# A change to a kernel

A Trainium2 kernel in raw Bass. Each change is traced through the code before it is run; then its result is given, and at the end why.

## The inputs

The reference program's inputs, by name, type and shape:

~~~text
x: float32 [16, 64, 256]
ctx_512: float32 [16, 64, 64]
L0_xattn_Wq: float32 [2048, 256]
L0_xattn_w_kc_q: float32 [16, 128, 192]
L0_xattn_w_kc_kv: float32 [16, 128, 64]
L0_xattn_W_qr: float32 [16, 192, 64]
L0_xattn_W_kr: float32 [16, 64, 64]
L0_xattn_Wo: float32 [256, 2048]
L0_ffn_router_w: float32 [16, 256]
L0_ffn_expert_bias: float32 [16]
L0_ffn_gate_proj: float32 [16, 256, 224]
L0_ffn_up_proj: float32 [16, 256, 224]
L0_ffn_down_proj: float32 [16, 224, 256]
~~~

## The kernel

This version passes the check below. Parts that the changes do not touch are left out, as marked.

~~~python
from contextlib import ExitStack
import numpy as np
import concourse.bass as bass
from concourse import mybir
F32 = mybir.dt.float32
F16 = mybir.dt.float16
I32 = mybir.dt.int32
U32 = mybir.dt.uint32
ALU = mybir.AluOpType
ACT = mybir.ActivationFunctionType
AX = mybir.AxisListType
P = 128
B, S, D = 16, 64, 256
L, DC = 64, 64
H, K, CQ, R = 16, 128, 192, 64
E, F, TOPK = 16, 224, 4
T = B * S // P
IC = D // P
FH = F // 2
# ... lines 20 to 22 left out
XR = D + E
NT = (B * S * TOPK - E) // P + E
UN = 4
# ... lines 26 to 29 left out
C_IDN, C_ROPE_C, C_ROPE_S, C_HALF, C_IOTA, C_STEP, C_UPTO, C_G, C_TRI, C_END = (
    int(v) for v in np.cumsum([0, P, DC, DC, 2, P, T, E * E, 1, P]))
def build(nc, x, ctxd, const, wqrp, wkrb, kcqT_a, kcqp_b, wq, kckv, woT, rwT, bias, wgu, wd, out):
    with ExitStack() as es:
        def sb(name, shape, dt=F32):
            return es.enter_context(nc.sbuf_tensor(name, shape, dt))
        def sem(name):
            return es.enter_context(nc.semaphore(name))
        X = sb("X", [P, T, D])
        XN = sb("XN", [P, T, D])
        XNT = sb("XNT", [P, IC, T * P])
        KVD = sb("KVD", [P, B, DC])
        CN = sb("CN", [P, C_END])
        IDN = CN[:, C_IDN:C_IDN + P]
# ... lines 44 to 51 left out
        KR = sb("KR", [P, B, DC])
        KVT = sb("KVT", [P, B, L])
        QREG = sb("QREG", [P, H * CQ])
        WQR = QREG[:, NP * CQ:].rearrange("p (q c) -> p q c", q=NP)
        WKR = sb("WKR", [P, NP, P])
        WORK = sb("WORK", [P, 2 * H * K])
        KCA = WORK[:, 0:H * K].rearrange("p (h k) -> p h k", h=H)
        KCB = WORK[:, H * K:H * K + NP * K].rearrange("p (q k) -> p q k", q=NP)
        KT1 = WORK[:, H * K + NP * K:].rearrange("p (b d) -> p b d", d=DC)
        STAGE = sb("STAGE", [P, 2 * H * D])
        WQ = STAGE[:, 0:H * D].rearrange("p (h i) -> p h i", h=H)
        WO = STAGE[:, H * D:].rearrange("p (h i) -> p h i", h=H)
        WD = STAGE[0:FH, :].rearrange("p (e c i) -> p e c i", e=E, c=2)
        KCKV = sb("KCKV", [P, H, DC])
        CA = sb("CA", [P, H, DC])
        CB = sb("CB", [P, NP, 2, DC])
        EK = sb("EK", [P, H, DC])
        M = sb("M", [P, IC, H, DC])
        N = sb("N", [P, NP, D])
        GQ = QREG[:, 0:NP * P].rearrange("p (q n) -> p q n", q=NP)
        PR = WORK[:, 0:1024].rearrange("p (b q l) -> p b q l", b=2, q=NP)
        PT = WORK[:, 1024:2048].rearrange("p (b n) -> p b n", b=2)
        CT = WORK[:, 2048:3072].rearrange("p (q n) -> p q n", q=NP)
# ... lines 75 to 86 left out
        XE = sb("XE", [P, XR])
        XN2 = XE[:, 0:D]
        XN2C = sb("XN2C", [P, IC, P])
        RW = sb("RW", [P, IC, E])
        BI = sb("BI", [P, E])
        LG = sb("LG", [P, E])
        M8 = sb("M8", [P, 8])
        I8 = sb("I8", [P, 8], U32)
        I4F = sb("I4F", [P, TOPK])
        D4 = sb("D4", [P, TOPK])
        W4 = sb("W4", [P, TOPK])
        S4 = sb("S4", [P, 1])
        R4 = sb("R4", [P, 1])
        OH = sb("OH", [P, TOPK, E])
        OW = sb("OW", [P, TOPK, E])
        OR = sb("OR", [P, TOPK, E])
        MT = sb("MT", [P, E], F16)
        IOTAH = sb("IOTAH", [P, P], F16)
        TRI = sb("TRI", [P, P], F16)
        ONES = sb("ONES", [P, P], F16)
        RUN = sb("RUN", [P, E])
        RK = sb("RK", [P, E])
        RK4 = sb("RK4", [P, TOPK])
        RI4 = sb("RI4", [P, TOPK], I32)
        J4 = sb("J4", [P, TOPK], I32)
        S4I = sb("S4I", [P, TOPK], I32)
        S4F = sb("S4F", [P, TOPK])
        EJ4 = sb("EJ4", [P, TOPK])
        TOK = sb("TOK", [P, 1])
        OHS = sb("OHS", [P, TOPK, P], F16)
        VEJ = sb("VEJ", [P, TOPK, P], F16)
        CMP = sb("CMP", [P, E, T])
        TE = sb("TE", [P, E])
        TR = sb("TR", [P, E])
        CUM = sb("CUM", [P, E, E])
        CI = sb("CI", [P, E])
# ... lines 123 to 129 stand in the diff
        SLOT = sb("SLOT", [P, NG * UN + AHEAD + BEHIND, 2], U32)
        IDX = sb("IDX", [P, UN, 2], U32)
        XG = XN[:, 0:5, :].rearrange("p t i -> p (t i)")[:, 0:UN * XR].rearrange("p (u i) -> p u i", u=UN)
        XGT = XN[:, 5:7, :].rearrange("p t (c n) -> p t c n", c=IC)
        YW = WORK[:, 0:UN * D].rearrange("p (u i) -> p u i", u=UN)
        WC = sb("WC", [P, UN])
        ZERO = sb("ZERO", [P, D])
        WGU = sb("WGU", [P, E, IC, 2 * F])
        SG = WORK[:, 3072:3072 + 2 * F].rearrange("p (b f) -> p b f", b=2)
        AC = WORK[:, 3584:3584 + 2 * F].rearrange("p (b f) -> p b f", b=2)
        ACT_T = CA[0:FH, :, :].rearrange("p h d -> p (h d)")[:, 0:4 * P].rearrange("p (b c n) -> p b c n", b=2, c=2)
        bank = [es.enter_context(nc.psum_tensor(f"bank{i}", [P, 512], F32)) for i in range(8)]
        ld = {n: sem(f"ld_{n}") for n in ("x0", "x1", "kv", "const", "qr0", "qr1", "kc0", "kc1", "wq0", "wq1", "wq2", "wq3",
                                          "kckv", "wo0", "wo1", "router", "wgu", "wd")}
        setup = sem("setup")
        ln_stats, ln_aggr, ln_eps, ln_rstd, ln_done = (sem(n) for n in ("ln_stats", "ln_aggr", "ln_eps", "ln_rstd", "ln_done"))
        ropa, ropc = sem("rope_products"), sem("rope_done")
        xt_done, xt_evac = sem("xt_done"), sem("xt_evac")
        kvt_done, kvt_evac = sem("kvt_done"), sem("kvt_evac")
        cb_zero, c_done, c_evac = sem("cb_zero"), sem("c_done"), sem("c_evac")
        ek_done, ek_evac = sem("ek_done"), sem("ek_evac")
        m_done, m_evac = sem("m_done"), sem("m_evac")
        n_done, n_evac = sem("n_done"), sem("n_evac")
        g_done, g_evac = sem("g_done"), sem("g_evac")
        s_done, max_done, exp_done = sem("s_done"), sem("max_done"), sem("exp_done")
        rcp_done, norm_done = sem("rcp_done"), sem("norm_done")
        pt_done, pt_evac = sem("pt_done"), sem("pt_evac")
        ctx_done, ctx_evac = sem("ctx_done"), sem("ctx_evac")
        out_done, x1_done = sem("out_done"), sem("x1_done")
        l2_stats, l2_aggr, l2_eps, l2_rstd, l2_done = (sem(n) for n in ("l2_stats", "l2_aggr", "l2_eps", "l2_rstd", "l2_done"))
        xt2_done, xt2_evac = sem("xt2_done"), sem("xt2_evac")
        ej_done, tok_done, rk_read = sem("ej_done"), sem("tok_done"), sem("rk_read")
# ... lines 162 to 168 stand in the diff
        xg_done, xg_evac = sem("xg_done"), sem("xg_evac")
        scaled, added, merged = sem("scaled"), [sem("added_even"), sem("added_odd")], sem("merged")
        gu_done, silu_done, act_done = sem("gu_done"), sem("silu_done"), sem("act_done")
        at_done, at_evac = sem("at_done"), sem("at_evac")
        y_done, wc_done, spread = sem("y_done"), sem("wc_done"), sem("spread_step")
        rows = nc.dram_tensor("rows", (B * S, XR), F32, kind="Internal").ap()
        odd = nc.dram_tensor("odd", (B * S, D), F32, kind="Internal").ap()
        def nth_gather(q, j):
            return 16 * (q + j // UN + 1)
        def nth_add(q, j):
            return 16 * (UN // 2 * q + j // 2 + 1)
        def no_tile(t):
            return isinstance(t, int) and not 0 <= t < T
        def outside(g):
            return isinstance(g, int) and g < 0
        def experts(engine, g, n, least=0, most=E - 1):
            _, e = nc.values_load_multi_w_load_instructions(
                TAB[0:1, bass.ds(g, n)], engines=(engine,), min_val=least, max_val=most,
                skip_runtime_bounds_check_because="the table is made of minima with E - 1 and of a count of tiles")
            return list(e)
        def tiles_used(engine):
            return experts(engine, P - 1, 1, B * S * TOPK // P, NT)[0]
        def positive(n):
            return not isinstance(n, int) or n > 0
        block = es.enter_context(nc.Block())
        @block.sync
        def _(sp):
# ... lines 196 to 198 left out
            for g in range(2):
                part(WQR, wqrp, g, 4).then_inc(ld[f"qr{g}"], 16)
            for g in range(2):
                part(KCA, kcqT_a, g, 8).then_inc(ld[f"kc{g}"], 16)
                part(KCB, kcqp_b, g, 4).then_inc(ld[f"kc{g}"], 16)
            for g in range(4):
                part(WQ, wq, g, 4).then_inc(ld[f"wq{g}"], 16)
            sp.dma_start(KCKV[:, :, :], kckv).then_inc(ld["kckv"], 16)
            for g in range(2):
                part(WO, woT, g, 8).then_inc(ld[f"wo{g}"], 16)
            sp.dma_start(RW[:, :, :], rwT).then_inc(ld["router"], 16)
            sp.dma_start(BI[:, :], bias).then_inc(ld["router"], 16)
            sp.dma_start(WGU[:, :, :, :], wgu).then_inc(ld["wgu"], 16)
            sp.wait_ge(m_done, 4)
            sp.wait_ge(n_done, 4)
            sp.dma_start(WD, wd).then_inc(ld["wd"], 16)
            sp.wait_ge(setup, 2)
            sp.dma_start(odd.rearrange("(t p) i -> p t i", p=P), ZERO[:, :].unsqueeze(1).to_broadcast([P, T, D])).then_inc(zeroed, 16)
            def store(t):
                if not no_tile(t):
                    sp.wait_ge(x1_done, t + 1)
                    sp.dma_start(out[bass.ts(t, P), :], X[:, bass.ds(t, 1), :].rearrange("p a i -> p (a i)")).then_inc(x1_stored, 16)
                    sp.wait_ge(l2_done, t + 1)
                    sp.dma_start(rows[bass.ts(t, P), 0:D], XE[:, 0:D]).then_inc(row_stored, 16)
                if not no_tile(t - 1):
                    sp.wait_ge(wt_done, t)
                    sp.dma_start(rows[bass.ts(t - 1, P), D:XR], XE[:, D:XR]).then_inc(weight_stored, 16)
# ... lines 226 to 230 left out
        def _(gp):
# ... lines 232 to 235 left out
            for u in range(2):
                gp.wait_ge(ln_eps, u + 1)
                h = slice(T // 2 * u, T // 2 * (u + 1))
                gp.tensor_tensor(RSTD[:, h], VE[:, h], MH[:, :].to_broadcast([P, T // 2]), ALU.pow).then_inc(ln_rstd, 1)
            gp.wait_ge(ld["kv"], 16)
            gp.wait_ge(ld["const"], 16)
            hd = DC // 2
            for lo in (0, hd):
                src = hd - lo
                gp.tensor_tensor(KT1[:, :, lo:lo + hd], KVD[:, :, src:src + hd],
                                 RS[:, lo:lo + hd].unsqueeze(1).to_broadcast([P, B, hd]), ALU.mult).then_inc(ropa, 1)
            gp.wait_ge(ropc, 1)
            def rstd2(t):
                if no_tile(t):
# ... lines 250 to 258 left out
            gp.wait_ge(tab_ready, 2)
            used = tiles_used(mybir.EngineType.Pool)
            gp.wait_ge(slots_ready, 1)
            def met(*waits):
                waits = [(s, n if isinstance(n, int) else gp.to_reg(n)) for s, n in waits if positive(n)]
# ... lines 264 to 274 left out
            def add(q, j, rows_of):
# ... lines 276 to 279 left out
                gp.indirect_dma_start(out=out if j % 2 == 0 else odd,
                                      out_offset=bass.IndirectOffsetOnAxis(ap=rows_of, axis=0),
                                      in_=YW[:, j % UN, :], in_offset=None, bounds_check=B * S - 1, oob_is_err=False,
                                      compute_op=ALU.add).then_inc(added[j % 2], 16)
            for j in range(AHEAD):
                gather(0, j, SLOT[:, j, 0:1])
            def steps(q, ks):
                for k in ks:
                    gather(q, k + AHEAD, IDX[:, k, 0:1])
                    add(q, k - BEHIND, IDX[:, k, 1:2])
            def tail(q, k):
                for j in (k, k + 1):
                    met((idx_ready, UN * q + j + 1))
                    add(q, j - BEHIND, IDX[:, j % UN, 1:2])
                met(*((added[j % 2], nth_add(q, j - BEHIND)) for j in (k, k + 1)))
                gp.dma_start(out.rearrange("(p t) i -> p (t i)", p=P), odd.rearrange("(p t) i -> p (t i)", p=P),
                             accum_op=ALU.add, max_dma_last_dim=8 * D * 4).then_inc(merged, 16)
# ... lines 297 to 305 left out
        def _(act):
            def evac(dst, src):
                return act.activation(dst, src, ACT.Copy)
# ... lines 309 to 311 left out
            for g in range(2):
                part(WKR, wkrb, g, 4).then_inc(ld[f"qr{g}"], 16)
            for g in range(2):
                part(X, x, g, 4).then_inc(ld[f"x{g}"], 16)
            act.dma_start(CN[:, :], const).then_inc(ld["const"], 16)
            act.dma_start(KVD[:, :, :], ctxd).then_inc(ld["kv"], 16)
            def rotated(g):
                act.wait_ge(c_done, g + 1)
                evac(CA[:, 4 * g:4 * g + 4, :], bank[g][:, 0:256].rearrange("p (h d) -> p h d", h=4)).then_inc(c_evac, 1)
                act.wait_ge(cb_zero, 1)
                for u, lo in enumerate(HALVES):
                    evac(CB[lo, 2 * g:2 * g + 2, u, :],
                         bank[g][lo, 2 * P:2 * P + 2 * DC].rearrange("p (q d) -> p q d", q=2)).then_inc(c_evac, 1)
            def compressed(g):
                act.wait_ge(ek_done, g + 1)
                evac(EK[:, 4 * g:4 * g + 4, :],
                     bank[4 + g][:, 0:256].rearrange("p (h d) -> p h d", h=4)).then_inc(ek_evac, 1)
            def absorbed(g):
                act.wait_ge(m_done, g + 1)
                evac(M[:, :, 4 * g:4 * g + 4, :],
                     bank[g][:, :].rearrange("p (c h d) -> p c h d", c=IC, h=4)).then_inc(m_evac, 1)
            def inputs(g):
                act.wait_ge(xt_done, g + 1)
                evac(XNT[:, :, 2 * g * P:(2 * g + 2) * P],
                     bank[4 + g][:, :].rearrange("p (c n) -> p c n", c=IC)).then_inc(xt_evac, 1)
# ... lines 337 to 344 left out
            def queries(t, g):
                if no_tile(t):
                    return
                act.wait_ge(g_done, 2 * t + g + 1)
                if positive(t):
                    act.wait_ge(s_done, 2 * t)
                evac(GQ[:, 4 * g:4 * g + 4, :], bank[g][:, :].rearrange("p (q n) -> p q n", q=4)).then_inc(g_evac, 1)
            def exp(t, b):
                if no_tile(t):
                    return
                act.wait_ge(max_done, 2 * t + b + 1)
                if positive(t):
                    act.wait_ge(pt_done, 2 * t + b - 1)
                for q in range(NP):
                    to = q if b == 0 else q ^ 1
                    act.activation(PR[:, b, to, :], bank[2 + b][:, q * L:(q + 1) * L], ACT.Exp, bias=NM[:, b, q:q + 1],
                                   accum_out=SM[:, b, to:to + 1]).then_inc(exp_done, 1)
            def pt(t, b):
                if no_tile(t):
                    return
                act.wait_ge(pt_done, 2 * t + b + 1)
                if positive(t):
                    act.wait_ge(ctx_done, 2 * t)
                evac(PT[:, b, :], bank[2 + b][:, :]).then_inc(pt_evac, 1)
            def latent(t, b):
                if no_tile(t):
                    return
                act.wait_ge(ctx_done, 2 * t + 2)
                if positive(t):
                    act.wait_ge(out_done, t)
                to = CT[:, :, 64 * b:64 * b + 64].rearrange("p (j r) s -> p j r s", r=2)
                if b:
                    to = to[:, :, ::-1, :]
                evac(to, bank[4 + b][:, :].rearrange("p (j r s) -> p j r s", j=NP // 2, r=2)).then_inc(ctx_evac, 1)
            def xt2(t):
                if no_tile(t):
                    return
# ... lines 382 to 388 stand in the diff
                act.wait_ge(rt, 6 * t + 2)
                act.activation(D4[:, :], D4[:, :], ACT.Exp, accum_out=S4[:, :]).then_inc(top_exp, 1)
# ... lines 391 to 398 stand in the diff
                queries(i + 1, 1)
                latent(i, 0)
                latent(i, 1)
            queries(0, 0)
            queries(0, 1)
            for i in range(T + 2):
                step(i)
            act.wait_ge(tab_ready, 2)
            used = tiles_used(mybir.EngineType.Activation)
            act.wait_ge(slots_ready, 2)
            def index(q, k):
                g = UN * q + k
                n = nth_add(q, k - UN - BEHIND)
                if positive(n):
                    act.wait_ge(added[k % 2], n)
                act.activation(IDX[:, k % UN, :], SLOT[:, bass.ds(g + AHEAD, 1), :].rearrange("p a i -> p (a i)"),
                               ACT.Copy).then_inc(idx_ready, 1)
            def rows_t(q, j):
                g = UN * q + j
                if outside(g):
                    return
                act.wait_ge(xg_done, g + 1)
                if positive(g - 1):
                    act.wait_ge(gu_done, g - 1)
                evac(XGT[:, j % 2, :, :], bank[j % 2][:, 0:IC * P].rearrange("p (c n) -> p c n", c=IC)).then_inc(xg_evac, 1)
            def silu(q, j):
# ... lines 425 to 428 left out
                if positive(g - 1):
                    act.wait_ge(act_done, g - 1)
                act.activation(SG[:, j % 2, :], bank[2 + j % 2][:, 0:F], ACT.Silu).then_inc(silu_done, 1)
            def act_t(q, j):
# ... lines 433 to 436 left out
                if positive(g - 1):
                    act.wait_ge(y_done, g - 1)
                evac(ACT_T[:, j % 2, :, :], bank[4 + j % 2][0:FH, 0:2 * P].rearrange("p (c n) -> p c n", c=2)).then_inc(at_evac, 1)
# ... lines 440 to 458 left out
        def _(dve):
# ... lines 460 to 463 left out
            for u in range(2):
                half = range(T // 2 * u, T // 2 * (u + 1))
                dve.wait_ge(ld[f"x{u}"], 16)
# ... lines 467 to 472 left out
                dve.tensor_scalar(VE[:, half.start:half.stop], MV[:, half.start:half.stop, 1], EPS, None,
                                  ALU.add).then_inc(ln_eps, 1)
            def normalize(u):
                dve.wait_ge(ln_rstd, u + 1)
                for t in range(T // 2 * u, T // 2 * (u + 1)):
                    dve.tensor_scalar(XN[:, t, :], X[:, t, :], MV[:, t, 0:1], RSTD[:, t:t + 1],
                                      ALU.subtract, ALU.mult).then_inc(ln_done, 1)
            normalize(0)
            dve.wait_ge(ld["kv"], 16)
            dve.wait_ge(ld["const"], 16)
            dve.tensor_tensor(KR[:, :, :], KVD[:, :, :], RC[:, :].unsqueeze(1).to_broadcast([P, B, DC]),
                              ALU.mult).then_inc(ropa, 1)
            dve.wait_ge(ropa, 3)
            dve.tensor_tensor(KR[:, :, :], KR[:, :, :], KT1[:, :, :], ALU.add).then_inc(ropc, 1)
# ... lines 487 to 492 left out
            def maximum(t, b):
                if no_tile(t):
# ... lines 495 to 498 left out
            def norm(t, b):
                if no_tile(t):
                    return
                u = 2 * t + b
                dve.wait_ge(exp_done, NP * (u + 1))
                dve.reciprocal(RI[:, b, :], SM[:, b, :]).then_inc(rcp_done, 1)
                dve.wait_ge(rcp_done, u + 1)
                dve.tensor_tensor(PR[:, b, :, :], PR[:, b, :, :], RI[:, b, :].unsqueeze(2).to_broadcast([P, NP, L]),
                                  ALU.mult).then_inc(norm_done, 1)
# ... lines 508 to 510 left out
            def residual(t):
                if no_tile(t):
                    return
                dve.wait_ge(out_done, t + 1)
                xt = X[:, bass.ds(t, 1), :].rearrange("p a i -> p (a i)")
                dve.tensor_tensor(xt, bank[6][:, 0:D], xt, ALU.add).then_inc(x1_done, 1)
                wait_alone(x1_done, t + 1)
                dve.bn_stats(ST62[:, :], xt).then_inc(l2_stats, 1)
                wait_alone(l2_stats, t + 1)
                dve.bn_aggr(MV2[:, :], ST62[:, :]).then_inc(l2_aggr, 1)
                dve.wait_ge(l2_aggr, t + 1)
                dve.tensor_scalar(VE2[:, :], MV2[:, 1:2], EPS, None, ALU.add).then_inc(l2_eps, 1)
            def norm2(t):
                if no_tile(t):
                    return
                dve.wait_ge(l2_rstd, t + 1)
                if positive(t):
                    dve.wait_ge(xt2_done, t)
                    dve.wait_ge(row_stored, 16 * t)
                xt = X[:, bass.ds(t, 1), :].rearrange("p a i -> p (a i)")
                dve.tensor_scalar(XN2[:, :], xt, MV2[:, 0:1], RSTD2[:, :], ALU.subtract, ALU.mult).then_inc(l2_done, 1)
            def router(t):
                if no_tile(t):
# ... lines 534 to 540 stand in the diff
                dve.tensor_scalar(D4[:, :], M8[:, 0:TOPK], M8[:, 0:1], None, ALU.subtract).then_inc(rt, 1)
                dve.max_index(I8[:, :], M8[:, :], LG[:, :]).then_inc(rt, 1)
                dve.wait_ge(rt, r + 3)
                dve.tensor_copy(I4F[:, :], I8[:, 0:TOPK]).then_inc(rt, 1)
                dve.wait_ge(rt, r + 4)
                if positive(t):
                    dve.wait_ge(wt_done, t)
                dve.tensor_tensor(OH[:, :, :], IOTA.unsqueeze(1).to_broadcast([P, TOPK, E]),
                                  I4F[:, :].unsqueeze(2).to_broadcast([P, TOPK, E]), ALU.is_equal).then_inc(rt, 1)
                dve.wait_ge(rt, r + 5)
                with nc.allow_low_precision(reason="a sum of at most one 1 is exact"):
                    dve.tensor_reduce(MT[:, :], OH[:, :, :].rearrange("p k e -> p e k"), AX.X, ALU.add).then_inc(mt_done, 1)
            def weights_scale(t):
                r = 6 * t
                dve.wait_ge(top_exp, t + 1)
                dve.reciprocal(R4[:, :], S4[:, :]).then_inc(rt, 1)
                dve.wait_ge(rt, r + 6)
                dve.tensor_scalar(W4[:, :], D4[:, :], R4[:, :], None, ALU.mult).then_inc(xtra, 1)
            def weights_place(t):
                dve.wait_ge(xtra, 2 * t + 1)
                dve.tensor_tensor(OW[:, :, :], OH[:, :, :], W4[:, :].unsqueeze(2).to_broadcast([P, TOPK, E]),
                                  ALU.mult).then_inc(xtra, 1)
            def weights_sum(t):
                dve.wait_ge(xtra, 2 * t + 2)
                if positive(t):
                    dve.wait_ge(weight_stored, 16 * t)
                dve.tensor_reduce(XE[:, D:XR], OW[:, :, :].rearrange("p k e -> p e k"), AX.X, ALU.add).then_inc(wt_done, 1)
            def weights(t):
                if no_tile(t):
                    return
                weights_scale(t)
                weights_place(t)
                weights_sum(t)
            def tally(t):
                if no_tile(t):
                    return
                r = 7 * t
# ... lines 578 to 586 stand in the diff
                                  ALU.mult).then_inc(rk, 1)
                dve.wait_ge(rk, r + 2)
                dve.tensor_reduce(RK4[:, :], OR[:, :, :], AX.X, ALU.add).then_inc(rk, 1)
                dve.wait_ge(rk, r + 3)
                dve.tensor_copy(RI4[:, :], RK4[:, :]).then_inc(rk, 1)
                dve.wait_ge(rk, r + 4)
                dve.tensor_scalar(J4[:, :], RI4[:, :], 7, None, ALU.arith_shift_right).then_inc(rk, 1)
                dve.tensor_scalar(S4I[:, :], RI4[:, :], P - 1, None, ALU.bitwise_and).then_inc(rk, 1)
                dve.wait_ge(rk, r + 6)
                dve.tensor_copy(S4F[:, :], S4I[:, :]).then_inc(rk, 1)
                dve.scalar_tensor_tensor(EJ4[:, :], I4F[:, :], float(T), J4[:, :], ALU.mult, ALU.add).then_inc(ej_done, 1)
            def rank_rows(t, k):
# ... lines 599 to 615 stand in the diff
                maximum(i, 0)
                maximum(i, 1)
# ... lines 618 to 639 stand in the diff
            rank(T - 3)
            router(T - 2)
# ... lines 642 to 651 stand in the diff
                              STEP.unsqueeze(1).to_broadcast([P, E, T]), ALU.is_gt).then_inc(tb, 1)
            rank_rows(T - 1, 0)
            dve.wait_ge(tb, 1)
            dve.tensor_reduce(TE[:, :], CMP[:, :, :], AX.X, ALU.add).then_inc(tb, 1)
            rank_rows(T - 1, 1)
            dve.wait_ge(tb, 2)
            dve.tensor_tensor(CUM[:, :, :], TE[:, :].unsqueeze(1).to_broadcast([P, E, E]), UPTO, ALU.mult).then_inc(tb, 1)
            dve.tensor_scalar(TR[:, :], TE[:, :], -1.0, float(T), ALU.mult, ALU.add).then_inc(tb, 1)
# ... lines 660 to 666 stand in the diff
            weights_scale(T - 1)
            dve.wait_ge(tb, 7)
            dve.tensor_reduce(EG[:, 0:2], FL[:, :, :], AX.X, ALU.add).then_inc(tb, 1)
            weights_place(T - 1)
            dve.wait_ge(tb, 8)
            dve.tensor_scalar(EG[:, 3:4], EG[:, 1:2], GCOL, float(P), ALU.add, ALU.min).then_inc(tb, 1)
            dve.tensor_scalar(EG[:, 2:3], EG[:, 0:1], float(E - 1), None, ALU.min).then_inc(tb, 1)
# ... lines 674 to 684 stand in the diff
            dve.tensor_scalar(INVZ[:, :], bank[5][:, 0:NT], 0.0, float(NOWHERE), ALU.is_equal, ALU.mult).then_inc(tb, 1)
            dve.wait_ge(tb, 11)
            dve.scalar_tensor_tensor(SLOT[:, AHEAD + BEHIND:AHEAD + BEHIND + NT, 1], bank[5][:, 0:NT], -1.0, INVZ[:, :],
                                     ALU.add, ALU.add).then_inc(slots_ready, 1)
            def weight(q, j, e):
                g = UN * q + j
                if outside(g):
                    return
                dve.wait_ge(gathered[j % UN], nth_gather(q, j))
                if positive(g - UN + 1):
                    dve.wait_ge(scaled, g - UN + 1)
                dve.tensor_copy(WC[:, j % UN:j % UN + 1], XG[:, j % UN, bass.ds(D + e, 1)]).then_inc(wc_done, 1)
            def product(q, j):
                g = UN * q + j
                if outside(g):
                    return
                dve.wait_ge(silu_done, g + 1)
                if positive(g - 1):
                    dve.wait_ge(at_done, g - 1)
                dve.tensor_tensor(AC[:, j % 2, :], SG[:, j % 2, :], bank[2 + j % 2][:, F:2 * F], ALU.mult).then_inc(act_done, 1)
            def weigh(q, j):
# ... lines 706 to 710 left out
                if positive(nth_add(q, j - UN)):
                    dve.wait_ge(added[j % 2], nth_add(q, j - UN))
                dve.tensor_scalar(YW[:, j % UN, :], bank[6 + j % 2][:, 0:D], WC[:, j % UN:j % UN + 1], None,
                                  ALU.mult).then_inc(scaled, 1)
# ... lines 715 to 733 left out
        def _(pe):
            def rotated(g):
                pe.wait_ge(ld[f"qr{g // 2}"], 32)
                for q in range(2 * g, 2 * g + 2):
# ... lines 738 to 741 left out
                    for u in HALVES:
                        last = pe.matmul(bank[g][u, o:o + DC], WQR[:, q, P:CQ], WKR[:, q, u], start=True, stop=True)
                last.then_inc(c_done, 1)
            def compressed(g):
                pe.wait_ge(ld[f"kc{g // 2}"], 32)
                pe.wait_ge(c_evac, 3 * g + 3)
                for q in range(2 * g, 2 * g + 2):
                    o = (q % 2) * P
                    for v in range(2):
# ... lines 751 to 753 left out
                        for u in HALVES:
                            last = pe.matmul(bank[4 + g][u, to], KCA[:, 2 * q + v, u], CA[:, 2 * q + v, :],
                                             start=False, stop=True)
                last.then_inc(ek_done, 1)
            def absorbed(g):
                pe.wait_ge(ld[f"wq{g}"], 16)
                pe.wait_ge(ek_evac, g + 1)
                for h in range(4 * g, 4 * g + 4):
                    for c in range(IC):
                        o = (4 * c + h % 4) * DC
                        for u in HALVES:
                            last = pe.matmul(bank[g][u, o:o + DC], WQ[:, h, c * P + u.start:c * P + u.stop], EK[:, h, :],
                                             start=True, stop=True)
                last.then_inc(m_done, 1)
            def inputs(g):
                pe.wait_ge(ld["const"], 16)
                pe.wait_ge(ek_evac, g + 1)
                pe.wait_ge(ln_done, 2 * g + 2)
                for t in (2 * g, 2 * g + 1):
                    for c in range(IC):
                        o = c * 2 * P + (t % 2) * P
                        last = pe.transpose(bank[4 + g][:, o:o + P], XN[:, t, c * P:(c + 1) * P], IDN)
                last.then_inc(xt_done, 1)
            def contexts():
                pe.wait_ge(ropc, 1)
                pe.wait_ge(xt_evac, 2)
                for b in range(B):
                    rows = HALVES[b % 2]
                    for u in HALVES:
                        last = pe.matmul(bank[4 + b % 2][u, (b // 2) * L:(b // 2 + 1) * L], KR[rows, b, :], IDN[rows, rows],
                                         start=True, stop=True)
                last.then_inc(kvt_done, 1)
            def output_weights(j):
                pe.wait_ge(ld["kckv"], 16)
                pe.wait_ge(ld[f"wo{j // 2}"], 16)
                pe.wait_ge(xt_evac, 4)
                pe.wait_ge(kvt_evac, 2)
                for h2 in range(2):
                    for p2 in range(2):
                        h = 4 * j + 2 * p2 + h2
                        last = pe.matmul(bank[(6, 7, 4, 5)[j]][64 * p2:64 * p2 + 64, h2 * D:(h2 + 1) * D], KCKV[:, h, :],
                                         WO[:, h, :], start=True, stop=True)
                last.then_inc(n_done, 1)
            pe.wait_ge(setup, 1)
            for _ in range(7):
                pe.matmul(bank[7][:, 0:D], ZERO[:, 0:P], ZERO[:, :], start=True, stop=True)
# ... lines 800 to 807 left out
            def query(t, g, q):
                if no_tile(t):
                    return
                if q == 0 and positive(t):
                    pe.wait_ge(g_evac, 2 * t + g - 1)
                h = 8 * g + 2 * q
                for c in range(IC):
                    last = pe.matmul(bank[g][:, q * P:(q + 1) * P], M[:, c, h:h + 2, :].rearrange("p h d -> p (h d)"),
                                     XNT[:, c, bass.ts(t, P)], start=(c == 0), stop=(c == IC - 1))
                if q == 3:
                    last.then_inc(g_done, 1)
            def score(t, q):
                if no_tile(t):
                    return
                if q == 0 and positive(t):
                    pe.wait_ge(pt_evac, 2 * t)
                elif q == 0:
                    pe.wait_ge(kvt_evac, 2)
                if q in (0, 4):
                    pe.wait_ge(g_evac, 2 * t + 1 + q // 4)
                for b in range(2):
                    for lo in (0, 64):
                        to = lo if b == 0 else 64 - lo
                        m = pe.matmul(bank[2 + b][to:to + 64, q * L:(q + 1) * L], GQ[lo:lo + 64, q, 64 * b:64 * b + 64],
                                      KVT[lo:lo + 64, 2 * t + b, :], start=True, stop=True)
                if q == NP - 1:
                    m.then_inc(s_done, 2)
            def transposed(t, b):
                if no_tile(t):
                    return
                pe.wait_ge(norm_done, 2 * t + b + 1)
                for j in range(4):
                    last = pe.transpose(bank[2 + b][:, j * P:(j + 1) * P],
                                        PR[:, b, 2 * j:2 * j + 2, :].rearrange("p q l -> p (q l)"), IDN)
                last.then_inc(pt_done, 1)
            def attend(t):
                if no_tile(t):
                    return
# ... lines 846 to 854 stand in the diff
                        m = pe.matmul(bank[4 + b][to:to + 64, :],
                                      KR[lo:lo + 64, 2 * t + b, :],
                                      PT[lo:lo + 64, b, :], start=True, stop=True)
                m.then_inc(ctx_done, 2)
            def project(t, q):
                if no_tile(t):
                    return
                if q == 0:
# ... lines 863 to 907 stand in the diff
                    score(i, q)
                route(i - 2)
                if first:
                    for j in range(4):
                        output_weights(j)
                for q in range(NP // 2):
                    project(i - 1, q)
# ... lines 915 to 933 stand in the diff
                for q in range(4):
                    query(0, g, q)
# ... lines 936 to 945 stand in the diff
            pe.wait_ge(tab_ready, 2)
            pe.wait_ge(ld["wgu"], 16)
            pe.wait_ge(ld["wd"], 16)
            def turn(q, j):
                g = UN * q + j
                if outside(g):
                    return
                pe.wait_ge(gathered[j % UN], nth_gather(q, j))
                if positive(g - 1):
                    pe.wait_ge(xg_evac, g - 1)
                for c in range(IC):
                    last = pe.transpose(bank[j % 2][:, c * P:(c + 1) * P], XG[:, j % UN, c * P:(c + 1) * P], IDN)
                last.then_inc(xg_done, 1)
            def gate_up(q, j, e):
                g = UN * q + j
                if outside(g):
                    return
                pe.wait_ge(xg_evac, g + 1)
                if positive(g - 1):
                    pe.wait_ge(act_done, g - 1)
                for c in range(IC):
                    last = pe.matmul(bank[2 + j % 2][:, 0:2 * F], XGT[:, j % 2, c, :],
                                     WGU[:, bass.ds(e, 1), c, :].rearrange("p a f -> p (a f)"),
                                     start=(c == 0), stop=(c == IC - 1))
                last.then_inc(gu_done, 1)
            def turn_act(q, j):
# ... lines 972 to 975 left out
                if positive(g - 1):
                    pe.wait_ge(at_evac, g - 1)
                for c in range(2):
                    last = pe.transpose(bank[4 + j % 2][0:FH, c * P:(c + 1) * P], AC[:, j % 2, c * FH:(c + 1) * FH], IDN)
                last.then_inc(at_done, 1)
            def down(q, j, e):
# ... lines 982 to 985 left out
                if positive(g - 1):
                    pe.wait_ge(scaled, g - 1)
                for c in range(2):
                    last = pe.matmul(bank[6 + j % 2][:, 0:D], ACT_T[:, j % 2, c, :],
                                     WD[:, bass.ds(e, 1), c, :].rearrange("p a f -> p (a f)"),
                                     start=(c == 0), stop=(c == 1))
                last.then_inc(y_done, 1)
# ... lines 993 to 1013 left out
_OUT = ((B, S, D), "float32")
def kernel(**inputs):
# ... lines 1016 to 1039 left out
    arrays = {
        "x": a["x"].reshape(T, P, D).transpose(1, 0, 2),
# ... lines 1042 to 1047 left out
        "wq": w("Wq").reshape(H, K, D).transpose(1, 0, 2),
        "kckv": w("w_kc_kv").transpose(1, 0, 2),
        "woT": w("Wo").reshape(D, H, K).transpose(2, 1, 0),
        "rwT": f("router_w").reshape(E, IC, P).transpose(2, 1, 0),
        "bias": np.concatenate([f("expert_bias").reshape(1, E)] * P, axis=0),
        "wgu": np.concatenate([f("gate_proj"), f("up_proj")], axis=2).reshape(E, IC, P, 2 * F).transpose(2, 0, 1, 3),
        "wd": f("down_proj").reshape(E, 2, FH, D).transpose(2, 0, 1, 3),
# ... lines 1055 to 1058 left out
    res = nc.dram_tensor("out", (B * S, D), F32, kind="ExternalOutput").ap()
    build(nc, *args, res)
    r = run_bass_kernel_spmd(nc, [arrays], core_ids=[0])
    return r.results[0]["out"].reshape(B, S, D)
~~~

## The check

Each version is built for the chip and then run in the instruction-level simulator with its race detector on. The run must end, and the outputs must be finite and agree with the reference within bounds. A version can fail by a data race, a semaphore race, a deadlock, NaN or inf, wrong values, a read of memory that it has not written, or a refusal by the build. The simulator fills memory that was never written with NaN and refuses most reads of bytes that still belong to an earlier tile. The race detector takes semaphore waits and drains, with what follows from them, as order. Queue order serves between TensorE's matmuls and transposes, except in the row-tile case below; on another engine it does not order a compute instruction's write after an earlier compute instruction's read, whatever the distance. It also counts as data races, when nothing orders them, two engines on one PSUM bank and 32-partition quadrant, reads included; two matmuls from different row tiles of one tiling mode into one bank and quadrant; and two Pool instructions in which different Q7 cores both read or both write the same 16 partitions, the cores being counted from each operand's start partition. A wait on an engine's compute instruction covers its earlier compute instructions. Most reads of SBUF or PSUM bytes last written under another tensor's name are refused, padding included.

## Change 1, to the kernel above

~~~diff
--- before.py
+++ after.py
@@ -123,7 +123,7 @@
         FL = sb("FL", [P, 2, E])
         EG = sb("EG", [P, 4])
         TAB = sb("TAB", [1, P], I32)
-        INVT = WORK[:, 0:P]
+        INVT = sb("INVT", [P, P])
         OHC = WORK[:, P:2 * P]
         OHCT = WORK[:, 2 * P:3 * P]
         INVZ = sb("INVZ", [P, NT])
@@ -162,7 +162,7 @@
         lg_done, lg_read, rt = sem("lg_done"), sem("lg_read"), sem("router_step")
         top_exp, xtra, wt_done = sem("top_exp"), sem("weights_step"), sem("weights_done")
         casts, mt_done, rk_done, rk = sem("casts"), sem("mt_done"), sem("rk_done"), sem("rank_step")
-        ohs_done, inv_done, tb, tab_done, tab_ready = sem("ohs_done"), sem("inv_done"), sem("table_step"), sem("tab_done"), sem("tab_ready")
+        ohs_done, inv_done, inv_read, tb, tab_done, tab_ready = sem("ohs_done"), sem("inv_done"), sem("inv_read"), sem("table_step"), sem("tab_done"), sem("tab_ready")
         slots_ready, row_stored, weight_stored = sem("slots_ready"), sem("row_stored"), sem("weight_stored")
         x1_stored, zeroed = sem("x1_stored"), sem("zeroed")
         idx_ready, gathered = sem("idx_ready"), [sem(f"gathered{k}") for k in range(UN)]
@@ -382,7 +382,7 @@
                 act.wait_ge(xt2_done, t + 1)
                 if positive(t):
                     act.wait_ge(lg_done, t)
-                evac(XN2C[:, :, :], bank[4][:, 0:D].rearrange("p (c n) -> p c n", c=IC)).then_inc(xt2_evac, 1)
+                evac(XN2C[:, :, :], bank[7][:, 0:D].rearrange("p (c n) -> p c n", c=IC)).then_inc(xt2_evac, 1)
             def top(t):
                 if no_tile(t):
                     return
@@ -391,8 +391,8 @@
             def step(i):
                 xt2(i - 2)
                 exp(i, 0)
+                exp(i, 1)
                 top(i - 2)
-                exp(i, 1)
                 pt(i, 0)
                 queries(i + 1, 0)
                 pt(i, 1)
@@ -534,7 +534,9 @@
                     return
                 r = 6 * t
                 dve.wait_ge(lg_done, t + 1)
-                dve.tensor_tensor(LG[:, :], bank[4][:, D:D + E], BI[:, :], ALU.add).then_inc(lg_read, 1)
+                if not positive(t):
+                    dve.wait_ge(ld["router"], 32)
+                dve.tensor_tensor(LG[:, :], bank[7][:, D:D + E], BI[:, :], ALU.add).then_inc(lg_read, 1)
                 wait_alone(lg_read, t + 1)
                 dve.max(M8[:, :], LG[:, :]).then_inc(rt, 1)
                 dve.wait_ge(rt, r + 1)
@@ -578,9 +580,9 @@
                 if positive(t):
                     dve.wait_ge(rk, r)
                 dve.wait_ge(rk_done, t + 1)
-                dve.tensor_tensor(RK[:, :], bank[5][:, 0:E], RUN[:, :], ALU.add).then_inc(rk, 1)
+                dve.tensor_tensor(RK[:, :], bank[6][:, D + P:D + P + E], RUN[:, :], ALU.add).then_inc(rk, 1)
                 dve.wait_ge(rk, r + 1)
-                dve.tensor_tensor(RUN[:, :], bank[5][:, E:2 * E], RUN[:, :], ALU.add).then_inc(rk_read, 1)
+                dve.tensor_tensor(RUN[:, :], bank[6][:, D + P + E:D + P + 2 * E], RUN[:, :], ALU.add).then_inc(rk_read, 1)
             def rank_split(t):
                 r = 7 * t
                 dve.tensor_tensor(OR[:, :, :], OH[:, :, :], RK[:, :].unsqueeze(1).to_broadcast([P, TOPK, E]),
@@ -599,17 +601,28 @@
                 if k == 0:
                     dve.wait_ge(rk, 7 * t + 7)
                     dve.wait_ge(inv_done, t + 1)
+                    dve.tensor_tensor(OHS[:, :, :], IOTAH[:, :].unsqueeze(1).to_broadcast([P, TOPK, P]),
+                                      S4F[:, :].unsqueeze(2).to_broadcast([P, TOPK, P]), ALU.is_equal).then_inc(ohs_done, 1)
+                elif k == 1:
                     dve.wait_ge(ej_done, t + 1)
-                dve.tensor_scalar(OHS[:, k, :], IOTAH[:, :], S4F[:, k:k + 1], None, ALU.is_equal).then_inc(ohs_done, 1)
-                dve.tensor_scalar(VEJ[:, k, :], IOTAH[:, :], EJ4[:, k:k + 1], TOK[:, :],
-                                  ALU.is_equal, ALU.mult).then_inc(ohs_done, 1)
+                    dve.tensor_tensor(VEJ[:, :, :], IOTAH[:, :].unsqueeze(1).to_broadcast([P, TOPK, P]),
+                                      EJ4[:, :].unsqueeze(2).to_broadcast([P, TOPK, P]), ALU.is_equal).then_inc(ohs_done, 1)
+                else:
+                    dve.wait_ge(ohs_done, 3 * t + 2)
+                    dve.tensor_scalar(VEJ[:, :, :], VEJ[:, :, :], TOK[:, :], None, ALU.mult).then_inc(ohs_done, 1)
+            def inverse(t):
+                if no_tile(t):
+                    return
+                dve.wait_ge(inv_done, t + 2)
+                dve.wait_ge(inv_read, t)
+                dve.tensor_tensor(INVT[:, :], bank[6][:, D:D + P], INVT[:, :], ALU.add).then_inc(inv_read, 1)
             def rank(t):
                 if no_tile(t):
                     return
                 rank_split(t)
-                for k in range(TOPK):
+                for k in range(3):
                     rank_rows(t, k)
-                dve.wait_ge(ohs_done, 8 * t + 8)
+                dve.wait_ge(ohs_done, 3 * t + 3)
                 dve.tensor_scalar(TOK[:, :], TOK[:, :], float(P), None, ALU.add).then_inc(tok_done, 1)
             def step(i, first=False):
                 rank(i - 3)
@@ -618,22 +631,23 @@
                 if first:
                     for j in range(4):
                         output_weights(j)
+                norm(i, 0)
                 router(i - 2)
-                norm(i, 0)
                 residual(i - 1)
                 norm(i, 1)
                 norm2(i - 1)
                 weights(i - 2)
                 tally(i - 2)
+                inverse(i - 3)
             dve.tensor_copy(IOTAH[:, :], CN[:, C_IOTA:C_IOTA + P]).then_inc(casts, 1)
             dve.tensor_copy(TRI[:, :], CN[:, C_TRI:C_TRI + P]).then_inc(casts, 1)
             dve.memset(ONES[:, :], 1.0).then_inc(casts, 1)
             dve.memset(RUN[:, :], 0.0).then_inc(casts, 1)
+            dve.memset(INVT[:, :], 0.0).then_inc(casts, 1)
             dve.memset(SLOT[:, :, 0], 0).then_inc(casts, 1)
             dve.memset(SLOT[:, :, 1], NOWHERE).then_inc(casts, 1)
             dve.tensor_scalar(TOK[:, :], GCOL, 1.0, None, ALU.add).then_inc(casts, 1)
-            dve.wait_ge(casts, 7)
-            dve.wait_ge(ld["router"], 32)
+            dve.wait_ge(casts, 8)
             dve.sem_inc(inv_done, 1)
             for i in range(T):
                 step(i, first=(i == 0))
@@ -642,10 +656,12 @@
             weights(T - 2)
             residual(T - 1)
             tally(T - 2)
+            inverse(T - 3)
             norm2(T - 1)
             rank(T - 2)
             router(T - 1)
             tally(T - 1)
+            inverse(T - 2)
             rank_split(T - 1)
             dve.wait_ge(rk_read, T)
             dve.tensor_tensor(CMP[:, :, :], RUN[:, :].unsqueeze(2).to_broadcast([P, E, T]),
@@ -660,7 +676,6 @@
             rank_rows(T - 1, 2)
             dve.wait_ge(tb, 4)
             dve.tensor_reduce(CI[:, :], CUM[:, :, :], AX.X, ALU.add).then_inc(tb, 1)
-            rank_rows(T - 1, 3)
             dve.wait_ge(tb, 5)
             dve.scalar_tensor_tensor(FL[:, 1, :], CI[:, :], GCOL, TR[:, :], ALU.is_le, ALU.mult).then_inc(tb, 1)
             dve.tensor_scalar(FL[:, 0, :], CI[:, :], GCOL, None, ALU.is_le).then_inc(tb, 1)
@@ -674,11 +689,10 @@
             weights_sum(T - 1)
             dve.wait_ge(tb, 10)
             dve.tensor_scalar(OHC[:, :], IOTAP, EG[:, 3:4], None, ALU.is_equal).then_inc(spread, 1)
-            dve.wait_ge(inv_done, T + 1)
-            dve.tensor_copy(INVT[:, :], bank[7][:, 0:P]).then_inc(spread, 1)
+            inverse(T - 1)
             dve.wait_ge(tab_done, 1)
-            dve.tensor_copy(OHCT[:, :], bank[6][:, P:2 * P]).then_inc(spread, 1)
-            dve.tensor_copy(TAB[:, 0:P - 1], bank[6][0:1, 0:P - 1]).then_inc(tab_ready, 1)
+            dve.tensor_copy(OHCT[:, :], bank[4][:, P:2 * P]).then_inc(spread, 1)
+            dve.tensor_copy(TAB[:, 0:P - 1], bank[4][0:1, 0:P - 1]).then_inc(tab_ready, 1)
             dve.tensor_copy(TAB[:, P - 1:P], CI[0:1, E - 1:E]).then_inc(tab_ready, 1)
             dve.wait_ge(tab_done, 2)
             dve.tensor_scalar(SLOT[:, 0:NT, 0], bank[5][:, 0:NT], -1.0, 0.0, ALU.add, ALU.max).then_inc(slots_ready, 1)
@@ -846,9 +860,6 @@
                 pe.wait_ge(pt_evac, 2 * t + 2)
                 if positive(t):
                     pe.wait_ge(ctx_evac, 2 * t)
-                if positive(t - 1):
-                    pe.wait_ge(lg_read, t - 1)
-                    pe.wait_ge(rk_read, t - 1)
                 for b in range(2):
                     for lo in (0, 64):
                         to = lo if b == 0 else 64 - lo
@@ -863,45 +874,48 @@
                     pe.wait_ge(ctx_evac, 2 * t + 2)
                     if positive(t):
                         pe.wait_ge(x1_done, t)
+                    if positive(t - 1):
+                        pe.wait_ge(rk_read, t - 1)
+                    if positive(t - 2):
+                        pe.wait_ge(inv_read, t - 2)
                 m = pe.matmul(bank[6][:, 0:D], CT[:, q, :], N[:, q, :], start=(q == 0), stop=(q == NP - 1))
                 if q == NP - 1:
                     m.then_inc(out_done, 1)
-            def latents(t, b):
-                return 2 * min(t, T - 1) + b + 1 if isinstance(t, int) else 2 * t + b + 1
             def route(t):
                 if no_tile(t):
                     return
                 pe.wait_ge(l2_done, t + 1)
-                pe.wait_ge(ctx_evac, latents(t + 1, 0))
                 if positive(t):
                     pe.wait_ge(lg_read, t)
                 for c in range(IC):
-                    last = pe.transpose(bank[4][:, c * P:(c + 1) * P], XN2[:, c * P:(c + 1) * P], IDN)
+                    last = pe.transpose(bank[7][:, c * P:(c + 1) * P], XN2[:, c * P:(c + 1) * P], IDN)
                 last.then_inc(xt2_done, 1)
             def logits(t):
                 if no_tile(t):
                     return
                 pe.wait_ge(xt2_evac, t + 1)
+                if not positive(t):
+                    pe.wait_ge(ld["router"], 32)
                 for c in range(IC):
-                    last = pe.matmul(bank[4][:, D:D + E], XN2C[:, c, :], RW[:, c, :], start=(c == 0), stop=(c == IC - 1))
+                    last = pe.matmul(bank[7][:, D:D + E], XN2C[:, c, :], RW[:, c, :], start=(c == 0), stop=(c == IC - 1))
                 last.then_inc(lg_done, 1)
             def ranks(t):
                 if no_tile(t):
                     return
                 pe.wait_ge(mt_done, t + 1)
-                pe.wait_ge(ctx_evac, latents(t + 1, 1))
                 if positive(t):
                     pe.wait_ge(rk_read, t)
-                pe.matmul(bank[5][:, 0:E], TRI[:, :], MT[:, :], start=True, stop=True)
-                pe.matmul(bank[5][:, E:2 * E], ONES[:, :], MT[:, :], start=True, stop=True).then_inc(rk_done, 1)
+                pe.matmul(bank[6][:, D + P:D + P + E], TRI[:, :], MT[:, :], start=True, stop=True)
+                pe.matmul(bank[6][:, D + P + E:D + P + 2 * E], ONES[:, :], MT[:, :], start=True, stop=True).then_inc(rk_done, 1)
             def invert(t):
                 if no_tile(t):
                     return
-                first, last = isinstance(t, int) and t == 0, isinstance(t, int) and t == T - 1
-                pe.wait_ge(ohs_done, 8 * t + 8)
+                if positive(t):
+                    pe.wait_ge(inv_read, t)
+                pe.wait_ge(ohs_done, 3 * t + 3)
                 for k in range(TOPK):
-                    m = pe.matmul(bank[7][:, 0:P], VEJ[:, k, :], OHS[:, k, :], start=(first and k == 0),
-                                  stop=(last and k == TOPK - 1))
+                    m = pe.matmul(bank[6][:, D:D + P], VEJ[:, k, :], OHS[:, k, :], start=(k == 0),
+                                  stop=(k == TOPK - 1))
                 m.then_inc(inv_done, 1)
             def step(i, first=False):
                 for q in range(NP):
@@ -915,19 +929,20 @@
                 logits(i - 2)
                 for q in range(NP // 2, NP):
                     project(i - 1, q)
-                ranks(i - 2)
-                invert(i - 3)
                 transposed(i, 0)
                 for q in range(4):
                     query(i + 1, 0, q)
                 transposed(i, 1)
                 for q in range(4):
                     query(i + 1, 1, q)
+                if not no_tile(i - 1):
+                    pe.wait_ge(x1_done, i)
+                invert(i - 3)
+                ranks(i - 2)
                 if first:
                     pe.wait_ge(n_evac, 4)
                 attend(i)
             pe.wait_ge(setup, 2)
-            pe.wait_ge(ld["router"], 32)
             for g in range(2):
                 pe.wait_ge(m_evac, 2 * g + 2)
                 pe.wait_ge(xt_evac, 1)
@@ -936,10 +951,11 @@
             for i in range(T + 3):
                 step(i, first=(i == 0))
             pe.wait_ge(tb, 10)
-            pe.matmul(bank[6][0:1, 0:P], EG[:, 2:3], IDN, start=True, stop=True)
+            pe.matmul(bank[4][0:1, 0:P], EG[:, 2:3], IDN, start=True, stop=True)
             pe.wait_ge(spread, 1)
-            pe.transpose(bank[6][:, P:2 * P], OHC[:, :], IDN).then_inc(tab_done, 1)
-            pe.wait_ge(spread, 3)
+            pe.transpose(bank[4][:, P:2 * P], OHC[:, :], IDN).then_inc(tab_done, 1)
+            pe.wait_ge(spread, 2)
+            pe.wait_ge(inv_read, T)
             pe.matmul(bank[5][:, 0:NT], INVT[:, :], OHCT[:, 0:NT], start=True, stop=True).then_inc(tab_done, 1)
             for _ in range(5):
                 pe.matmul(bank[7][:, 0:D], ZERO[:, 0:P], ZERO[:, :], start=True, stop=True)
~~~

### Trace

**Step 1, the hunks.**
- INVT leaves WORK[:, 0:P] for its own fp32 [128,128] tensor. A semaphore `inv_read` is new.
- ACT `xt2` reads bank 7 instead of bank 4. `exp(i, 1)` moves before `top(i-2)`.
- DVE `router` reads bank 7, with the wait on `ld["router"]` moved to tile 0. `tally` reads bank 6 columns 384:416 instead of bank 5.
- `rank_rows` now has three increments of `ohs_done` per tile. `inverse(t)` adds bank 6 columns 256:384 into INVT.
- `norm(i, 0)` precedes `router`. A memset of INVT is added and `casts` goes to 8. The tail is rearranged, and `spread` now reaches 2.
- PE: `attend` loses two waits, `project` gains two, and `route` and `logits` use bank 7. `ranks` and `invert` use bank 6 and move after the queries, behind `x1_done`. The table uses bank 4.

**Step 2, INVT and the start.** Who writes INVT before its first read? `dve.memset(INVT[:, :], 0.0)` does. Increments of `casts` are IOTAH, TRI, ONES, RUN, INVT, SLOT twice and TOK, which makes 8, and `dve.wait_ge(casts, 8)` matches. INVT grows by 512 bytes per partition. The printed tensors come to roughly 201 KiB of about 208, with WGU 56 and STAGE 32 the largest, so the half KiB has room as far as the printed declarations show.

**Step 3, ACT order.** Can `exp(i, 1)` before `top(i-2)` stall? It needs `max_done` 2i+2, and both maxima stand at the head of the DVE step. It also needs `pt_done` 2i from the previous PE step. `top` needs `rt` 6t+2 from `router(i-2)`, which now follows `norm(i, 0)`. That norm needs `exp(i, 0)` only, which ACT issues before `top`. `norm(i, 1)` needs `exp(i, 1)`, also ahead. No cycle forms.

**Step 4, bank 7.** PE `route(t)` waits `lg_read` t, so the DVE read of tile t-1 is over before the transposes. `logits(t)` waits `xt2_evac` t+1, so ACT has finished reading before columns 256:272 are written. DVE reads after `lg_done` t+1, and PE next touches the bank at `route(t+1)`, behind `lg_read` t+1. The ACT read and DVE read are separated by that same chain. The earlier user is `output_weights(1)` in step 0, and `pe.wait_ge(n_evac, 4)` before `attend(0)` closes it. For tile 0 both RW and BI have `wait_ge(ld["router"], 32)`, the full count of two DMAs.

**Step 5, the rank rows.** For t=0, `inv_done` 1 comes from `sem_inc`. Increments give `ohs_done` 1, 2, 3; k=2 waits 3·0+2=2 before the in-place multiply, and PE waits 3. For t=4: 13, 14, 15, with the wait at 14 and PE at 15. For t=7: 22, 23, 24, from the three calls in the tail. OHS and VEJ are overwritten only after `inv_done` t+1, so `invert(t-1)` has read them. S4F is read behind `rk` 7t+7, and EJ4 behind `ej_done`. TOK is written behind 3t+3. Does anything order the next TOK read after it? `norm` waits `rcp_done` on a later DVE instruction, and in the tail `router` waits on its own `rt` steps; either covers the TOK write. Values up to 1024 are exact in fp16. The operands are SBUF fp16 and fp32, legal on VectorE.

**Step 6, bank 6 in a middle step, i=5.** `project(4)` at q=0 waits `x1_done` 4, `rk_read` 3 (`tally(2)`, DVE step 4) and `inv_read` 2 (`inverse(1)`, DVE step 4). All DVE reads of bank 6 from step 4 are thus over. `residual(4)` reads after `out_done` 5, and PE waits `x1_done` 5 before `invert(2)`. Then `ranks(3)` writes the same bank. Does `inverse(2)` read while `ranks(3)` writes? `inv_done` alone would permit it. However DVE runs `tally(3)` first, which waits `rk_done` 4, and that is the last bank-6 matmul of the step. PE then goes to `attend` in banks 4 and 5. The suspicion fails on `dve.wait_ge(rk_done, t + 1)`.

**Step 7, first trips on bank 6.** Step 2: `ranks(0)` runs after `x1_done` 2. Step 3: `project(2)` waits `rk_read` 1; `invert(0)` needs no `inv_read`; `inverse(0)` waits `inv_done` 2 and `inv_read` 0. Step 4: `project(3)` waits `inv_read` 1. The guards `t - 1` and `t - 2` begin exactly where a predecessor exists.

**Step 8, last trips.** PE step 8: `project(7)`, `x1_done` 8, `invert(5)`, `ranks(6)`; DVE has `rank(5)`, `router(6)`, `residual(7)`, `tally(6)`, `inverse(5)`. PE step 9 has no `x1_done` wait, but `invert(6)` waits `inv_read` 6, after `tally(6)` in DVE order. `ranks(7)` follows; `tally(7)` precedes `inverse(6)`. PE step 10: `invert(7)` waits `inv_read` 7, hence after `tally(7)` too. `inverse(7)` waits `inv_done` 9 and `inv_read` 7 and brings the count to 8. No DVE wait requires a PE instruction queued behind its own dependency.

**Step 9, accumulation bits.** The Trainium skill's PSUM page says `first_mm` clears the bits of the whole bank in the written quadrants. Could `invert` with `start=(k == 0)` cut an open `project` group? All eight `project` matmuls of the step are issued earlier, with only bank-7 logits between them. The four `invert` matmuls are adjacent, and each `ranks` matmul is a whole group. Each clearing leaves data intact, so columns awaiting DVE survive. Summing per-tile results in fp32 with one nonzero contribution per slot is exact.

**Step 10, banks 4 and 5.** `attend` lost `lg_read` and `rk_read`, but those readers have moved banks. ACT latents remain and `ctx_evac` 2t covers them. The table writes bank 4 after `project(7)` waited `ctx_evac` 16.

**Step 11, table.** OHC gives `spread` 1, and OHCT gives 2; PE waits 2 and `inv_read` T=8, each matching its last increment. DVE reads bank 4 after `tab_done` 1. PE writes only banks 5 and 7 before `tab_ready` 2 covers the TAB and OHCT reads. The first `down` into bank 6 follows `inv_read` 8 in the PE queue. `tb` still counts 10 before the table, since the removed `rank_rows(T - 1, 3)` added none.

**Step 12, deadlock across engines.** In step i, PE before `attend(i)` needs `mt_done`, `ohs_done` and `x1_done`, all from DVE work ahead of `tally(i-2)`. DVE waits on `top_exp` from ACT, which stands before `pt(i, 0)`. ACT's `latent(i)` waits for `attend(i)`, and DVE's `inverse(i-3)` does not need it. The order has no loop. In-place hazards on D4, OH and MT keep their waits; `router(t+1)` writes MT after `tally(t)` waited `rk_done`.

**Step 13, weighing.** No fault was found. The riskiest new access is the `inverse` read of bank 6 beside `ranks`, closed by `tally`'s `rk_done` wait ahead of it. Left-out lines, such as other declarations, leave small doubt. The forecast is that the version passes.

Verdict before the run: it passes the check (chance of passing: 88 in 100).

### Result

The version passed the check. It also gave the right result on a Trainium2 chip.

## Why change 1 passed

A near version failed with a data race:

~~~text
PsumBankConflict: PSUM bank conflict (core 0): DVE READ(bank7) and the earlier PE WRITE(bank7) both use PSUM bank 7, partitions 0-31, and nothing orders them: the earlier instruction is PE instruction #483 and engine DVE is only synchronized with PE instructions through #445.
Prior Instruction I-2771 :  PE Matmult out=[dt.float32@bank7_set+384:[[512, 128], [1, 128]]] in=[dt.float32@CN_set:[[779, 128], [1, 128]], dt.float32@XE_set+128:[[272, 128], [1, 128]]] start_tensor_calc=True stop_tensor_calc=True is_transpose=True tile_size=(128, 128) tile_position=(0, 0)  update:S[xt2_done]++1
[cut]
~~~

From that version to this one (the hunks that bear on the fault; 5 others are left out):

~~~diff
--- before.py
+++ after.py
@@ -581,7 +581,7 @@
                     dve.wait_ge(rk, r)
                 dve.wait_ge(rk_done, t + 1)
-                dve.tensor_tensor(RK[:, :], bank[7][:, P:P + E], RUN[:, :], ALU.add).then_inc(rk, 1)
+                dve.tensor_tensor(RK[:, :], bank[6][:, D + P:D + P + E], RUN[:, :], ALU.add).then_inc(rk, 1)
                 dve.wait_ge(rk, r + 1)
-                dve.tensor_tensor(RUN[:, :], bank[7][:, P + E:P + 2 * E], RUN[:, :], ALU.add).then_inc(rk_read, 1)
+                dve.tensor_tensor(RUN[:, :], bank[6][:, D + P + E:D + P + 2 * E], RUN[:, :], ALU.add).then_inc(rk_read, 1)
             def rank_split(t):
                 r = 7 * t
@@ -616,5 +616,5 @@
                 dve.wait_ge(inv_done, t + 2)
                 dve.wait_ge(inv_read, t)
-                dve.tensor_tensor(INVT[:, :], bank[7][:, 0:P], INVT[:, :], ALU.add).then_inc(inv_read, 1)
+                dve.tensor_tensor(INVT[:, :], bank[6][:, D:D + P], INVT[:, :], ALU.add).then_inc(inv_read, 1)
             def rank(t):
                 if no_tile(t):
@@ -875,4 +875,8 @@
                     if positive(t):
                         pe.wait_ge(x1_done, t)
+                    if positive(t - 1):
+                        pe.wait_ge(rk_read, t - 1)
+                    if positive(t - 2):
+                        pe.wait_ge(inv_read, t - 2)
                 m = pe.matmul(bank[6][:, 0:D], CT[:, q, :], N[:, q, :], start=(q == 0), stop=(q == NP - 1))
                 if q == NP - 1:
@@ -882,6 +886,8 @@
                     return
                 pe.wait_ge(l2_done, t + 1)
+                if positive(t):
+                    pe.wait_ge(lg_read, t)
                 for c in range(IC):
-                    last = pe.transpose(bank[7][:, D + c * P:D + (c + 1) * P], XN2[:, c * P:(c + 1) * P], IDN)
+                    last = pe.transpose(bank[7][:, c * P:(c + 1) * P], XN2[:, c * P:(c + 1) * P], IDN)
                 last.then_inc(xt2_done, 1)
             def logits(t):
@@ -902,6 +906,6 @@
                 if positive(t):
                     pe.wait_ge(rk_read, t)
-                pe.matmul(bank[7][:, P:P + E], TRI[:, :], MT[:, :], start=True, stop=True)
-                pe.matmul(bank[7][:, P + E:P + 2 * E], ONES[:, :], MT[:, :], start=True, stop=True).then_inc(rk_done, 1)
+                pe.matmul(bank[6][:, D + P:D + P + E], TRI[:, :], MT[:, :], start=True, stop=True)
+                pe.matmul(bank[6][:, D + P + E:D + P + 2 * E], ONES[:, :], MT[:, :], start=True, stop=True).then_inc(rk_done, 1)
             def invert(t):
                 if no_tile(t):
@@ -911,5 +915,5 @@
                 pe.wait_ge(ohs_done, 3 * t + 3)
                 for k in range(TOPK):
-                    m = pe.matmul(bank[7][:, 0:P], VEJ[:, k, :], OHS[:, k, :], start=(k == 0),
+                    m = pe.matmul(bank[6][:, D:D + P], VEJ[:, k, :], OHS[:, k, :], start=(k == 0),
                                   stop=(k == TOPK - 1))
                 m.then_inc(inv_done, 1)
@@ -926,5 +930,4 @@
                 for q in range(NP // 2, NP):
                     project(i - 1, q)
-                invert(i - 3)
                 transposed(i, 0)
                 for q in range(4):
@@ -933,4 +936,7 @@
                 for q in range(4):
                     query(i + 1, 1, q)
+                if not no_tile(i - 1):
+                    pe.wait_ge(x1_done, i)
+                invert(i - 3)
                 ranks(i - 2)
                 if first:
~~~

The easiest place to break is DVE reading a PSUM bank that PE is already refilling. In the near version the transposes of `route` and the outputs of `ranks` and `invert` all lay in bank 7. There `route(t)` waited only for `l2_done`, which `norm2` raises before the same DVE step reaches `tally` and `inverse`. The message shows a transpose with `update:S[xt2_done]++1` unordered with a DVE read of bank 7. The message does not name the reader, but it is one of those two: `router(t - 1)` stands before `norm2(t)` in DVE order, so `l2_done` covers its read. Disjoint columns do not help: the PSUM page, like the message, goes by bank and quadrant.

Here `ranks` and `invert` write bank 6, so after the `output_weights` reads of step 0, which `n_evac` closes, the DVE reads of bank 7 in the loop are only those of `router`, and `route` waits `lg_read`. Bank 6 is shared by `project`, `invert` and `ranks`. `project(t)` waits `rk_read` t-1 and `inv_read` t-2, which end the previous step's DVE reads. `pe.wait_ge(x1_done, i)` keeps `invert` off the bank while `residual` reads. Within a step, `tally` waits `rk_done` before `inverse` reads, and `ranks` is PE's last write to bank 6. In the drain steps `invert` waits `inv_read` t.

The trace in hindsight. The forecast was right. Steps 6 to 8 decided it, with the `x1_done`, `rk_read` and `inv_read` waits and `rk_done` ahead of `inverse`; step 4 closed bank 7. One false statement, in step 3: "both maxima stand at the head of the DVE step". `rank(i - 3)` stands before them; it waits for `inv_done` i-2, which `invert(i-4)` gives in the previous PE step, so no cycle arises. Step 2's total of about 201 KiB counts only printed tensors, so the room also depended on left-out declarations; the passing build settles that space sufficed. The run also settles the doubt about left-out lines in step 13 as far as the check goes, and the chip gave the right result.

To carry over. When small matmul outputs move into a shared PSUM bank, list every engine's reads of that bank, whatever their columns, and check that each next PE write waits for the last of them, not for an earlier signal such as `l2_done`.
